# A change to a kernel

A Trainium2 kernel in raw Bass. Each change is traced through the code before it is run; then its result is given, and at the end why.

## The inputs

The reference program's inputs, by name, type and shape:

~~~text
x: float32 [64, 32, 128]
ctx_1024: float32 [64, 257, 128]
L0_xattn_Wv: float32 [128, 128]
L0_xattn_Wk: float32 [128, 128]
L0_xattn_Wq: float32 [128, 128]
L0_xattn_Wo: float32 [128, 128]
L0_xattn_bo: float32 [128]
L0_attn_W_dkv: float32 [128, 32]
L0_attn_W_uk: float32 [32, 512]
L0_attn_W_uv: float32 [32, 512]
L0_attn_W_dq: float32 [128, 64]
L0_attn_W_uq: float32 [64, 512]
L0_attn_W_qr: float32 [64, 256]
L0_attn_W_kr: float32 [128, 32]
L0_attn_W_out: float32 [512, 128]
L0_attn_idx_wq: float32 [128, 256]
L0_attn_idx_wk: float32 [128, 64]
L0_attn_idx_w: float32 [4]
L0_attn_raw_delta: float32 [16]
L0_ffn_w_router: float32 [8, 128]
L0_ffn_w_gate: float32 [8, 352, 128]
L0_ffn_w_up: float32 [8, 352, 128]
L0_ffn_w_down: float32 [8, 128, 352]
~~~

## The kernel

This version passes the check below. Parts that the changes do not touch are left out, as marked.

~~~python
import concourse.bass as bass
from concourse import mybir
from contextlib import ExitStack
import math
F32 = mybir.dt.float32
F32R = mybir.dt.float32r
I32 = mybir.dt.int32
ALU = mybir.AluOpType
ACT = mybir.ActivationFunctionType
AX = mybir.AxisListType
B, L, D = 64, 32, 128
S = 257
SP = 258
KC = 128
XH, XD = 16, 8
G = 4
T = B * L // 128
NH, DH, DR = 8, 64, 32
CKV, CQ = 32, 64
E, I = 8, 352
# ... lines 21 to 23 left out
TILES = (2 * B * L + E * 127) // 128
# ... lines 25 to 27 left out
def bc(ap, shape):
    return ap.broadcast_to(shape)
def f(ap):
# ... lines 31 to 37 stand in the diff
        def sb(name, shape, dt=F32, stack=held):
            return stack.enter_context(nc.sbuf_tensor(name, shape, dt))
        def sem(name):
            return held.enter_context(nc.semaphore(name))
        X = sb("X", [128, T, D])
        I128 = sb("I128", [128, 128])
        mean = sb("mean", [128, T])
        var = sb("var", [128, T])
        rstd = sb("rstd", [128, T])
# ... lines 47 to 55 stand in the diff
        BM = sb("BM", [128, 4])
        wrT = sb("wrT", [128, E])
        rank = sb("rank", [128, E])
        GW = sb("GW", [128, E * IP])
        UW = sb("UW", [128, E * IP])
        DW = sb("DW", [128, E * IC * D])
        RC = sb("RC", [128, routing.shape[1]])
        first = ExitStack()
        XL = sb("XL", [128, T, D], F32, first)
        XLT = sb("XLT", [128, T * 128], F32, first)
        CR = sb("CR", [128, 4, S], F32, first)
        KS = sb("KS", [128, 2, S], F32, first)
        V = sb("V", [KC, 4, 2, D], F32, first)
# ... lines 69 to 73 left out
        VLB = sb("VLB", [128, B, D], F32, first)
# ... lines 75 to 86 left out
        cpos, spos = sb("cpos", [128, 16], F32, first), sb("spos", [128, 16], F32, first)
        uqT = sb("uqT", [DH, NH, CQ], F32, first)
        ukT = sb("ukT", [DH, NH, CKV], F32, first)
        uvT = sb("uvT", [DH, NH, CKV], F32, first)
        woutS = PT[0:DH, :, :].rearrange("p a n -> p (a n)").rearrange("p (h d) -> p h d", h=NH)
        first.close()
# ... lines 93 to 117 stand in the diff
        xeT = sb("xeT", [128, T * 128])
        tk = sb("tk", [128, 6, T, E])
        tm = sb("tm", [128, 5, T])
# ... lines 121 to 126 left out
        before = sb("before", [128, E, E])
# ... lines 128 to 133 left out
        full, inner, tile_of, slot = (sb(n, [128, N2]) for n in ("full", "inner", "tile_of", "slot"))
        SA = sb("SA", [128, N2, 128])
        SE_ = sb("SE_", [128, N2, TILES])
        SV = sb("SV", [128, N2, 2, TILES])
# ... lines 138 to 146 left out
        PS = held.enter_context(nc.psum_tensor("PS", [128, 8, 512], F32))
        bank = [PS[:, i, :] for i in range(8)]
        in_x = [sem(f"in_x{n}") for n in range(4)]
        in_ident, in_sa, in_wqk, in_attn, in_moe, in_rot = (sem("in_" + n) for n in ("ident", "sa", "wqk", "attn", "moe", "rot"))
        in_ctx = [sem(f"in_ctx{j}") for j in range(4)]
        ln_step, std_ready, ln_out = sem("ln_step"), sem("std_ready"), sem("ln_out")
        x1_stats, x2_stats = sem("x1_stats"), sem("x2_stats")
# ... lines 154 to 158 left out
        absorbed, absorbed_out = sem("absorbed"), sem("absorbed_out")
        wqr_in = sem("wqr_in")
# ... lines 161 to 163 left out
        in_last, vl_proj, vl_copied, vl_stored, in_vl = (sem(n) for n in ("in_last", "vl_proj", "vl_copied", "vl_stored", "in_vl"))
        p_turned, pt_act, pt_dve, i_spread, r_turned, r_copied = (sem("p_turned"), sem("pt_act"), sem("pt_dve"),
            sem("i_spread"), sem("r_turned"), sem("r_copied"))
# ... lines 167 to 175 stand in the diff
            "gate_w", "up_w", "gate", "up", "silu", "hidden", "down", "ys", "summed", "out")}
        gathered = [sem(f"gathered{n}") for n in range(XRING)]
        scattered = [sem(f"scattered{n}") for n in range(YRING)]
        in_y = [sem(f"in_y{n}") for n in range(4)]
        stored = sem("stored")
        def owners_of(engine, own, s):
            _, got = nc.values_load_multi_w_load_instructions(offset[0:1, s:min(s + 4, TILES)], engines=[engine],
                                                              min_val=0, max_val=IP * (E - 1))
            own.extend(got)
        at = 0
        parts = {}
        for name, width in (("earlier", 128), ("ones", 128), ("tile_earlier", 128), ("per_expert", E), ("column", 128),
                            ("tile", TILES), ("spare", TILES), ("fills", T - 1), ("starts", T), ("row", N2), ("lower", E * E)):
# ... lines 189 to 198 stand in the diff
            def step(ins):
                ins.then_inc(ln_step, 1)
                done[0] += 1
                return done[0]
            half, dif, dev = lnt[:, 0, :], lnt[:, 1, :], lnt[:, 2, :]
            step(v.tensor_tensor(half, ST[:, :, 1], ST[:, :, 4], ALU.add))
# ... lines 205 to 220 left out
        def _(sp):
# ... lines 222 to 228 left out
            for dst, src in ((WqS, wq), (WkS, wk), (WvS, wv), (WoS, wo), (HM, head_mask)):
                sp.dma_start(dst[:, :], src).then_inc(in_wqk, 16)
            sp.dma_start(boB[:, :], bc(bo.unsqueeze(0), [128, D])).then_inc(in_wqk, 16)
            def load_ctx(k, j):
                if not isinstance(k, int) or k >= 4:
                    sp.wait_ge(v_proj, k - 3)
                sp.dma_start(CR[:, j, :], ctxT[:, bass.ds(k * S, S)]).then_inc(in_ctx[j], 16)
            for j in range(4):
                load_ctx(j, j)
# ... lines 238 to 245 stand in the diff
            for n in range(4):
                own = v_last[16 * n:16 * n + 16, :].unsqueeze(0)
                sp.dma_start(VLB[:, 16 * n:16 * n + 16, :], bc(own, [128, 16, D])).then_inc(in_vl, 16)
            for j in range(4):
                load_ctx(4 + j, j)
            sp.dma_start(GW[:, :], w_gate).then_inc(in_moe, 16)
            sp.dma_start(UW[:, :], w_up).then_inc(in_moe, 16)
            sp.dma_start(DW[:, :], w_down).then_inc(in_moe, 16)
# ... lines 254 to 274 left out
        def _(g):
# ... lines 276 to 281 left out
            def last_key(k, j):
# ... lines 283 to 285 left out
                own = VLB[:, bass.ds(k, 1), :].rearrange("p b (g d) -> p (b g) d", g=G)
                g.tensor_tensor(PL[:, j % 2, :, :], own, bc(PR[:, j % 2, :, S - 1:S], [128, G, L]), ALU.mult).then_inc(last_ready, 1)
            def spread_inverses(k, j):
# ... lines 289 to 291 left out
                shape = [128, G, 4, XD]
                g.tensor_tensor(RI[:, j % 2, :, :].rearrange("p g (h d) -> p g h d", d=XD), bc(BM[:, :].unsqueeze(1).unsqueeze(3), shape),
                                bc(rinv[:, :].unsqueeze(2).unsqueeze(3), shape), ALU.mult).then_inc(i_spread, 1)
            def sum_heads(k, j, unit):
# ... lines 296 to 302 left out
                g.tensor_tensor(OT[:, L * j:L * j + L], O2[:, 0, :], O2[:, 1, :], ALU.add).then_inc(o_summed, 1)
            def step(k, j, unit, last=False):
                last_key(k, j)
                spread_inverses(k, j)
                if not last:
# ... lines 308 to 315 stand in the diff
            g.wait_ge(ln_out, T)
            for n in range(4):
                s = slice(4 * n, 4 * n + 4)
                g.tensor_tensor(X[:, s, :], X[:, s, :], bc(boB[:, :].unsqueeze(1), [128, 4, D]), ALU.add).then_inc(x_biased, 1)
            g.wait_ge(q_scaled, 4)
            g.wait_ge(in_vl, 64)
            for k in range(4):
                step(k, k, 0)
            with g.Fori(1, T - 1) as i:
                for j in range(4):
                    step(4 * i + j, j, i)
# ... lines 327 to 349 stand in the diff
                g.tensor_tensor(SV[:, s, 1, :], SE_[:, s, :],
                                bc(WT[:, n, :].unsqueeze(2), [128, T, TILES]), ALU.mult).then_inc(c["weighed"], 1)
# ... lines 352 to 354 left out
            def gather(s):
                g.indirect_dma_start(XG[:, s % XRING, :], None, x_table[:, :],
                                     bass.IndirectOffsetOnAxis(IDX[:, s:s + 1], 0)).then_inc(gathered[s % XRING], 16)
# ... lines 358 to 369 left out
        def _(a):
# ... lines 371 to 401 left out
            def exps(k, j):
# ... lines 403 to 406 left out
                for gr in range(G):
                    a.wait_ge(max_ready, 4 * k + gr + 1)
                    src, bias = bank[gr][:, 0:S], nmax[:, gr:gr + 1]
# ... lines 410 to 415 left out
            def step(k, j, last=False):
                if not last or k + 1 < B:
                    exps(k + 1, j + 1)
                turned_copy(k)
                if not last or k + 3 < B:
                    k_copy(k + 3, j + 3)
                if not last or k + 2 < B:
                    v_copy(k + 2, (j + 2) % 4)
# ... lines 424 to 428 left out
            for k in range(4):
                step(k, k)
            with a.Fori(1, T - 1) as i:
                for j in range(4):
# ... lines 433 to 485 stand in the diff
                a.activation(xeT[:, 512 * n:512 * n + 512], bank[n][:, :], ACT.Copy).then_inc(c["xeT"], 1)
            for n in range(4):
                copied(n)
            a.wait_ge(c["pair"], 1)
            a.activation(WT[:, 0, :], tm[:, 4, :], ACT.Sigmoid, scale=-1.0).then_inc(c["w_out"], 1)
            a.activation(WT[:, 1, :], tm[:, 4, :], ACT.Sigmoid).then_inc(c["w_out"], 1)
            a.wait_ge(c["totals"], 1)
            a.activation(TOT[:, :], bank[6][:, 0:128], ACT.Copy).then_inc(c["tot_out"], 1)
# ... lines 494 to 503 left out
            own = []
# ... lines 505 to 520 left out
        def _(v):
# ... lines 522 to 581 left out
            def residual(unit):
                v.wait_ge(wo_done, unit + 1)
                xt = X[:, bass.ds(unit, 1), :].rearrange("p t d -> p (t d)")
# ... lines 585 to 587 left out
            def step(k, j, unit, last=False):
                invert_sums(k, j)
                if not last or k + 1 < B:
                    maxima(k + 1)
                if not isinstance(k, int) or k >= 1:
                    own_blocks(k - 1)
                if j == 1 and (not isinstance(unit, int) or unit >= 1):
                    residual(unit - 1)
                turned_copy(k)
# ... lines 597 to 604 left out
            with v.Fori(1, T - 1) as i:
                for j in range(4):
                    step(4 * i + j, j, i)
            for k in range(B - 4, B):
                step(k, k % 4, T - 1, True)
            own_blocks(B - 1)
# ... lines 611 to 710 stand in the diff
                v.tensor_scalar(xe[:, t, :], X[:, t, :], mean[:, t:t + 1], rstd[:, t:t + 1], ALU.subtract, ALU.mult).then_inc(c["xe"], 1)
            n = [0]
            def did(ins):
                n[0] += 1
                ins.then_inc(c["tk"], 1)
                return n[0]
            def small_step(ins):
                v.wait_ge(c["tk"], did(ins))
# ... lines 719 to 817 left out
        def _(t):
            t.wait_ge(in_ident, 16)
            def turn_x(n):
                for m in range(4):
                    t.wait_ge(ln_out, 4 * n + m + 1)
                    ins = t.transpose(bank[n][:, 128 * m:128 * m + 128], XL[:, 4 * n + m, :], I128[:, :])
# ... lines 824 to 831 left out
            for n in range(1, 4):
                turn_x(n)
# ... lines 834 to 840 stand in the diff
                t.wait_ge(v_copied, 2)
                for h in range(NH):
                    hp, r = h // 2, h % 2
                    ins = t.matmul(bank[6][32 * hp:32 * hp + 32, 128 * r:128 * r + 128], uvT[:, h, :], woutS[:, h, :], start=True, stop=True)
                ins.then_inc(absorbed, 1)
# ... lines 846 to 854 left out
            def project_values(k, j):
# ... lines 856 to 859 left out
                for ch in range(2):
                    ins = t.matmul(bank[6][:, D * ch:D * ch + D], CR[:, j, KC * ch:KC * ch + KC], WvS[:, :], start=True, stop=True)
                ins.then_inc(v_proj, 1)
            def score(k, j):
# ... lines 864 to 867 left out
                for gr in range(G):
                    rows = slice(32 * gr, 32 * gr + 32)
# ... lines 870 to 898 left out
            def step(k, j, unit, last=False):
                if not last or k + 1 < B:
                    score(k + 1, j + 1)
                if not isinstance(k, int) or k >= 1:
                    if last and j == 2:
                        t.wait_ge(x1_ready, unit)
                    weigh(k - 1, (j - 1) % 4)
                    if j == 1 and (not isinstance(unit, int) or unit >= 1):
                        project_out(unit - 1)
                    turn_inverses(k - 1, (j - 1) % 4)
                turn(k, j, 0)
                turn(k, j, 1)
                if not last or k + 2 < B:
                    project_values(k + 2, (j + 2) % 4)
                if not last or k + 3 < B:
                    project_keys(k + 3, j + 3, unit)
# ... lines 915 to 921 left out
            for k in range(4):
                if k == 0:
                    t.wait_ge(absorbed_out, 2)
                step(k, k, 0)
            with t.Fori(1, T - 1) as i:
                for j in range(4):
                    step(4 * i + j, j, i)
            for k in range(B - 4, B):
# ... lines 930 to 1011 stand in the diff
                    ins = t.matmul(bank[4][:, E * m:E * m + E], xeT[:, 128 * m:128 * m + 128], wrT[:, :], start=True, stop=True)
                ins.then_inc(c["logits"], 1)
            for n in range(4):
                for m in range(4):
                    t.wait_ge(c["xe"], 4 * n + m + 1)
                    ins = t.transpose(bank[n][:, 128 * m:128 * m + 128], xe[:, 4 * n + m, :], I128[:, :])
                ins.then_inc(c["turned"], 1)
# ... lines 1019 to 1028 left out
            for q in range(N2):
# ... lines 1030 to 1034 left out
                ins = t.matmul(bank[7][:, 128:128 + 2 * TILES], SA[:, q, :], SV[:, q, :, :].rearrange("p a s -> p (a s)"),
# ... lines 1036 to 1073 left out
def kernel(x, ctx_1024, L0_xattn_Wv, L0_xattn_Wk, L0_xattn_Wq, L0_xattn_Wo, L0_xattn_bo, L0_attn_W_dkv, L0_attn_W_uk,
# ... lines 1075 to 1086 left out
    rows = (np.arange(2)[None, :, None] * B * L + np.arange(T)[None, None, :] * 128 + p[:, None, None] - 2 * B * L).reshape(128, N2)
    routing = np.concatenate([
# ... lines 1089 to 1094 left out
        same(128 * np.arange(1, T)), same(128 * np.arange(T)), rows.astype(np.float32),
        same((np.arange(E)[None, :] < np.arange(E)[:, None]).astype(np.float32)),
    ], axis=1)
    arrays = {
        "x": a(x).reshape(B * L, D),
        "ctxT": a(ctx_1024).transpose(2, 0, 1).reshape(D, B * S),
# ... lines 1101 to 1107 stand in the diff
        "w_uvT": a(L0_attn_W_uv).reshape(CKV, NH, DH).transpose(2, 1, 0),
        "w_qr": a(L0_attn_W_qr).reshape(CQ, NH, DR),
        "w_out": a(L0_attn_W_out).reshape(NH, DH, D).transpose(1, 0, 2),
        "raw_delta": a(L0_attn_raw_delta),
# ... lines 1112 to 1125 left out
    aps = {n: nc.dram_tensor(n, v.shape, mybir.dt.from_np(v.dtype), kind="ExternalInput").ap() for n, v in arrays.items()}
    aps["out"] = nc.dram_tensor("out", (B * L, D), F32, kind="ExternalOutput").ap()
    aps["v_last"] = nc.dram_tensor("v_last", (B, D), F32, kind="Internal").ap()
    aps["x_table"] = nc.dram_tensor("x_table", (B * L, D), F32, kind="Internal").ap()
# ... lines 1130 to 1133 left out
~~~

## The check

Each version is built for the chip and then run in the instruction-level simulator with its race detector on. The run must end, and the outputs must be finite and agree with the reference within bounds. A version can fail by a data race, a semaphore race, a deadlock, NaN or inf, wrong values, a read of memory that it has not written, or a refusal by the build. The simulator fills memory that was never written with NaN and refuses most reads of bytes that still belong to an earlier tile.

## Change 1, to the kernel above

~~~diff
--- before.py
+++ after.py
@@ -31,7 +31,7 @@
     return ap.bitcast(F32)
 def counts(value):
     return not isinstance(value, int) or value > 0
-def build(nc, x, ctxT, ctx_last, v_last, wq, wk, wv, wo, bo, w_dq, w_kv, w_uqT, w_ukT, w_uvT, w_qr, w_out, raw_delta,
+def build(nc, x, ctxT, ctx_last, v_last, wq, wk, wv, wo, bo, w_dqT, w_kv, w_uqT, w_ukT, w_uvT, w_qr, w_out, raw_delta,
           w_router, w_gate, w_up, w_down, ident, head_mask, cos_pos, sin_pos, own_sequence, expert_rank, routing, x_table, y_table, out):
     held = ExitStack()
     with held:
@@ -47,9 +47,12 @@
         std = sb("std", [128, T])
         ST = sb("ST", [128, T, 6])
         lnt = sb("lnt", [128, 4, T])
-        WkvS = sb("WkvS", [128, CKV + DR])
-        WdqS = sb("WdqS", [128, CQ])
+        WdqT = sb("WdqT", [CQ, 128])
         WA = sb("WA", [CQ, NH, 2, 32])
+        WQK = sb("WQK", [128, 2, NH + 1, 32])
+        KB = sb("KB", [128, 2, 4, 2, 32])
+        CKB = sb("CKB", [128, 3, 2, 132])
+        shift = sb("shift", [128, T])
         Wvo = sb("Wvo", [128, 2, D])
         cosT = sb("cosT", [128, 16])
         sinT = sb("sinT", [128, 16])
@@ -93,25 +96,20 @@
         second = ExitStack()
         xl = sb("xl", [128, 2, 128], F32, second)
         xlT = sb("xlT", [128, 2, 128], F32, second)
-        cqT = sb("cqT", [CQ, 2, 128], F32, second)
-        RR = sb("RR", [128, 2, 9, 32], F32, second)
-        AB = sb("AB", [128, 2, 9, 32], F32, second)
-        EX = sb("EX", [128, 2, 9, 32], F32, second)
-        LG = sb("LG", [128, 2, 9, 32], F32, second)
-        SPL = sb("SPL", [128, 2, 9, 2, 16], F32, second)
-        MC = sb("MC", [128, 2, 9, 2, 16], F32, second)
-        MS = sb("MS", [128, 2, 9, 2, 16], F32, second)
-        TT = sb("TT", [128, 2, 10, 2, 32], F32, second)
-        XT = sb("XT", [128, 2, 5, 128], F32, second)
-        SS = sb("SS", [128, 2, 8, 32], F32, second)
-        SD = sb("SD", [128, 2, 8, 32], F32, second)
-        SE = sb("SE", [128, 2, 8, 32], F32, second)
-        SN = sb("SN", [128, 2, 8, 32], F32, second)
-        PTb = sb("PTb", [128, 2, 8, 32], F32, second)
-        CKB = sb("CKB", [128, 2, 4, 32], F32, second)
-        nm8 = sb("nm8", [128, 2, 8], F32, second)
-        s8 = sb("s8", [128, 2, 8], F32, second)
-        r8 = sb("r8", [128, 2, 8], F32, second)
+        AB = sb("AB", [128, 18, 32], F32, second)
+        EX = sb("EX", [128, 18, 32], F32, second)
+        LG = sb("LG", [128, 18, 32], F32, second)
+        SPL = sb("SPL", [128, 18, 2, 16], F32, second)
+        MC = sb("MC", [128, 18, 2, 16], F32, second)
+        MS = sb("MS", [128, 18, 2, 16], F32, second)
+        TT = sb("TT", [128, 2, 18, 2, 32], F32, second)
+        XT = sb("XT", [128, 2, 4, 4, 32], F32, second)
+        SD = sb("SD", [128, 16, 32], F32, second)
+        SE = sb("SE", [128, 2, 2, 128], F32, second)
+        PTb = sb("PTb", [128, 2, 2, 128], F32, second)
+        nm = sb("nm", [128, 16], F32, second)
+        inv = sb("inv", [128, 2, 2, 4], F32, second)
+        ON = sb("ON", [128, 2, 2, 4, 32], F32, second)
         OS = sb("OS", [128, 2, 2, 128], F32, second)
         second.close()
         xe = sb("xe", [128, T, 128])
@@ -167,9 +165,9 @@
         pv_done, o_masked, o_halved, o_summed, wo_done, x1_ready = (sem("pv_done"), sem("o_masked"), sem("o_halved"),
             sem("o_summed"), sem("wo_done"), sem("x1_ready"))
         b = {n: sem("b_" + n) for n in (
-            "xl", "turned", "xlT", "cqT", "kv", "q", "rr", "abs", "exp", "ln", "copied", "sp", "mc", "ms",
-            "rot", "dup", "T", "xt_a", "xt_v", "s", "ss", "max", "sub", "se", "sum", "inv", "norm", "pt", "pv",
-            "os", "o", "x2", "pe_ready", "kr", "ckv", "blocks")}
+            "zeroed", "shift", "xl", "turned", "xlT", "qkv", "abs", "exp", "ln", "copied", "blocks", "sp", "mc", "ms", "rot",
+            "T_first", "T_keys", "T_second", "xt_first", "keys", "xt_second", "s", "max", "sub", "se", "pt", "pt_out",
+            "pv", "inv", "on", "os", "o", "x2")}
         c = {n: sem("c_" + n) for n in (
             "xe", "turned", "xeT", "logits", "tk", "pair", "counted", "totals", "tot_out", "placed", "step", "steps",
             "owners", "chosen", "valued", "weighed", "listed", "ids", "w_out", "x_stored", "xg_turned", "xg_copied",
@@ -189,10 +187,9 @@
             parts[name] = RC[:, at:at + width]
             at += width
         PAIRS = T // 2
-        def first_of(i, s):
-            return 2 * i + s + 1
-        def second_of(i, s):
-            return 2 * i + s - 1
+        qkv = PS[:, 1:4, 0:384].rearrange("p b (c n) -> p b c n", c=2)
+        by_bank = lambda ap: ap.rearrange("p (b g) d -> p b (g d)", b=3)
+        weighted = PS[:, 6:8, 0:264].rearrange("p s (r n) -> p s r n", r=2)
         LN_STEPS = 8
         def finish_norm(v, n):
             done = [LN_STEPS * n]
@@ -238,8 +235,8 @@
             for dst, src in ((uqT[:, :, :], w_uqT), (ukT[:, :, :], w_ukT), (uvT[:, :, :], w_uvT), (woutS, w_out)):
                 sp.dma_start(dst, src).then_inc(in_attn, 16)
             sp.dma_start(WA[:, :, 1, :], w_qr).then_inc(wqr_in, 16)
-            sp.dma_start(WkvS[:, :], w_kv).then_inc(in_attn, 16)
-            sp.dma_start(WdqS[:, :], w_dq).then_inc(in_attn, 16)
+            sp.dma_start(WQK[:, :, NH, :], w_kv.rearrange("p (c d) -> p c d", c=2)).then_inc(wqr_in, 16)
+            sp.dma_start(WdqT[:, :], w_dqT).then_inc(wqr_in, 16)
             sp.wait_ge(vl_copied, 1)
             sp.dma_start(v_last, VL[:, :]).then_inc(vl_stored, 16)
             sp.wait_ge(vl_stored, 16)
@@ -308,8 +305,12 @@
                     mask_queries(k + 4, j)
                 if not isinstance(k, int) or k >= 1:
                     sum_heads(k - 1, (j - 1) % 4, unit - (j == 0))
+            g.memset(KB[:, :, :, :, :], 0.0).then_inc(b["zeroed"], 1)
             g.wait_ge(in_wqk, 96)
             g.wait_ge(in_rot, 64)
+            for n in range(3):
+                g.tensor_tensor(CKB[:, n, :, 128:132], bc(BM[:, :].unsqueeze(1), [128, 2, 4]),
+                                bc(BM[:, :].unsqueeze(1), [128, 2, 4]), ALU.mult).then_inc(b["zeroed"], 1)
             g.wait_ge(q_scaled, 1)
             for j in range(4):
                 mask_queries(j, j)
@@ -327,23 +328,16 @@
             for k in range(B - 4, B):
                 step(k, k % 4, T - 1, True)
             sum_heads(B - 1, 3, T - 1)
-            def first_stage(i):
-                for s in range(2):
-                    w = first_of(i, s)
-                    g.wait_ge(b["ckv"], w)
-                    if counts(w - 2):
-                        g.wait_ge(b["pv"], w - 2)
-                    g.tensor_tensor(CKB[:, s, :, :], bc(TT[:, s, 8, 0, :].unsqueeze(1), [128, 4, 32]),
-                                    bc(BM[:, :].unsqueeze(2), [128, 4, 32]), ALU.mult).then_inc(b["blocks"], 1)
-                for s in range(2):
-                    w = first_of(i, s)
-                    g.wait_ge(b["sp"], w)
-                    full = [128, 9, 2, 16]
-                    g.tensor_tensor(MS[:, s, :, :, :], SPL[:, s, :, :, :], bc(sinT[:, :].unsqueeze(1).unsqueeze(1), full), ALU.mult).then_inc(b["ms"], 1)
-            g.wait_ge(in_rot, 64)
-            first_stage(0)
-            with g.Fori(1, PAIRS) as i:
-                first_stage(i)
+            def blocks(n):
+                g.wait_ge(b["copied"], n + 1)
+                if n >= 3:
+                    g.wait_ge(b["pv"], n - 2)
+                shape = [128, 2, 4, 32]
+                own = TT[:, n % 2, :, 0, :].rearrange("p (s h) d -> p s h d", s=2)[:, :, NH, :]
+                g.tensor_tensor(CKB[:, n % 3, :, 0:128].rearrange("p s (j d) -> p s j d", j=4), bc(own.unsqueeze(2), shape),
+                                bc(BM[:, :].unsqueeze(1).unsqueeze(3), shape), ALU.mult).then_inc(b["blocks"], 1)
+            for n in range(PAIRS):
+                blocks(n)
             def value(n):
                 s = slice(n * N2 // 2, (n + 1) * N2 // 2)
                 g.tensor_tensor(SV[:, s, 0, :], SE_[:, s, :], bc(row_of[:, s].unsqueeze(2), [128, N2 // 2, TILES]), ALU.mult).then_inc(c["valued"], 1)
@@ -433,53 +427,85 @@
                     step(4 * i + j, j)
             for k in range(B - 4, B):
                 step(k, k % 4, True)
+            a.wait_ge(absorbed, 3)
+            a.activation(WQK[:, :, 0:NH, :].rearrange("p c h d -> p h c d"),
+                         bank[0][:, :].rearrange("p (h c d) -> p h c d", h=NH, c=2), ACT.Copy).then_inc(absorbed_out, 1)
             root(a, 1)
             a.add_instruction(mybir.InstLoadActFuncSet(name=nc.get_next_instruction_name(), act_func_set_id=6, ins=[], outs=[]))
-            def normed_turned(i):
+            a.wait_ge(b["shift"], 1)
+            a.wait_ge(b["zeroed"], 1)
+            def normed(n):
+                if n >= 1:
+                    a.wait_ge(b["turned"], n)
                 for s in range(2):
-                    a.wait_ge(b["turned"], first_of(i, s))
-                    a.activation(xlT[:, s, :], bank[s][:, 0:128], ACT.Copy).then_inc(b["xlT"], 1)
-            def softmax_exp(i):
-                for s in range(2):
-                    a.wait_ge(b["sub"], second_of(i, s))
-                    a.activation(SE[:, s, :, :], SD[:, s, :, :], ACT.Exp, scale=(DH + DR) ** -0.5).then_inc(b["se"], 1)
-            def softplus_exp(i):
-                for s in range(2):
-                    w = first_of(i, s)
-                    q = bank[2 + s][:, :].rearrange("p (h c d) -> p h c d", c=2, d=32)
-                    a.wait_ge(b["q"], w)
-                    a.activation(RR[:, s, 0:8, :], q[:, :, 1, :], ACT.Copy).then_inc(b["rr"], 1)
-                    a.wait_ge(b["rr"], w)
-                    a.wait_ge(b["kr"], w)
-                    a.activation(AB[:, s, :, :], RR[:, s, :, :], ACT.Abs).then_inc(b["abs"], 1)
-                    a.wait_ge(b["abs"], w)
-                    a.activation(EX[:, s, :, :], AB[:, s, :, :], ACT.Exp, scale=-1.0).then_inc(b["exp"], 1)
-            def softplus_log(i):
-                for s in range(2):
-                    w = first_of(i, s)
-                    a.wait_ge(b["exp"], w)
-                    a.activation(LG[:, s, :, :], EX[:, s, :, :], ACT.Ln, bias=1.0).then_inc(b["ln"], 1)
-                for s in range(2):
-                    q = bank[2 + s][:, :].rearrange("p (h c d) -> p h c d", c=2, d=32)
-                    a.activation(TT[:, s, 0:8, 0, :], q[:, :, 0, :], ACT.Copy).then_inc(b["copied"], 1)
-            def rotated(i):
-                for s in range(2):
-                    a.wait_ge(b["T"], first_of(i, s))
-                    a.activation(XT[:, s, 0:4, :].rearrange("p a n -> p (a n)"), bank[2 + s][:, :], ACT.Copy).then_inc(b["xt_a"], 1)
-            def step(i, before=True, after=True):
-                if before:
-                    softmax_exp(i)
-                softplus_exp(i)
-                if after:
-                    normed_turned(i + 1)
-                softplus_log(i)
-                rotated(i)
-            normed_turned(0)
-            step(0, before=False)
-            with a.Fori(1, PAIRS - 1) as i:
-                step(i)
-            step(PAIRS - 1, after=False)
-            softmax_exp(PAIRS)
+                    m = 2 * n + s
+                    ins = a.activation(xl[:, s, :], X[:, m, :], ACT.Identity, bias=shift[:, m:m + 1], scale=rstd[:, m:m + 1])
+                ins.then_inc(b["xl"], 1)
+            def normed_turned(n):
+                a.wait_ge(b["turned"], n + 1)
+                if n >= 1:
+                    a.wait_ge(b["qkv"], n)
+                a.activation(xlT[:, :, :].rearrange("p s n -> p (s n)"), bank[0][:, 0:256], ACT.Copy).then_inc(b["xlT"], 1)
+            def softplus_exp(n):
+                a.wait_ge(b["qkv"], n + 1)
+                a.activation(by_bank(AB[:, :, :]), qkv[:, :, 1, :], ACT.Abs).then_inc(b["abs"], 1)
+                a.wait_ge(b["abs"], n + 1)
+                a.activation(EX[:, :, :], AB[:, :, :], ACT.Exp, scale=-1.0).then_inc(b["exp"], 1)
+            def softplus_log(n):
+                a.wait_ge(b["exp"], n + 1)
+                if n >= 1:
+                    a.wait_ge(b["sp"], n)
+                a.activation(LG[:, :, :], EX[:, :, :], ACT.Ln, bias=1.0).then_inc(b["ln"], 1)
+            def latent_copy(n):
+                if n >= 2:
+                    a.wait_ge(b["T_second"], n - 1)
+                    a.wait_ge(b["blocks"], n - 1)
+                a.activation(TT[:, n % 2, :, 0, :].rearrange("p (b g) d -> p b g d", b=3),
+                             qkv[:, :, 0, :].rearrange("p b (g d) -> p b g d", g=6), ACT.Copy).then_inc(b["copied"], 1)
+            def turned_queries(n, s):
+                a.wait_ge(b["T_second" if s else "T_first"], n + 1)
+                if n >= 1:
+                    a.wait_ge(b["s"], n)
+                a.activation(XT[:, s, :, :, :].rearrange("p j n q -> p n j q"), bank[4][:, :].rearrange("p (n j q) -> p n j q", n=4, j=4),
+                             ACT.Copy).then_inc(b["xt_second" if s else "xt_first"], 1)
+            def turned_keys(n):
+                a.wait_ge(b["T_keys"], n + 1)
+                for r in range(2):
+                    rows = slice(64 * r, 64 * r + 64)
+                    own = KB[rows, :, :, r, :].rearrange("p s j k -> p (s j) k")
+                    ins = a.activation(own, bank[0][rows, 256:512].rearrange("p (m k) -> p m k", k=32), ACT.Copy)
+                ins.then_inc(b["keys"], 1)
+            def softmax_exp(n):
+                a.wait_ge(b["sub"], n + 1)
+                if n >= 1:
+                    a.wait_ge(b["pt"], n)
+                a.activation(SE[:, :, :, :].rearrange("p s r m -> p (s r m)"), SD[:, :, :].rearrange("p m k -> p (m k)"),
+                             ACT.Exp, scale=(DH + DR) ** -0.5).then_inc(b["se"], 1)
+            def probs_turned(n):
+                a.wait_ge(b["pt"], n + 1)
+                if n >= 1:
+                    a.wait_ge(b["pv"], n)
+                a.activation(PTb[:, :, :, :].rearrange("p s r q -> p (s r q)"), bank[5][:, :], ACT.Copy).then_inc(b["pt_out"], 1)
+            for n in range(-2, PAIRS + 2):
+                if 0 <= n - 2:
+                    probs_turned(n - 2)
+                if n + 2 < PAIRS:
+                    normed(n + 2)
+                if 0 <= n + 1 < PAIRS:
+                    softplus_exp(n + 1)
+                if 0 <= n < PAIRS:
+                    turned_queries(n, 0)
+                    turned_keys(n)
+                if 0 <= n + 1 < PAIRS:
+                    softplus_log(n + 1)
+                if 0 <= n < PAIRS:
+                    turned_queries(n, 1)
+                if 0 <= n + 1 < PAIRS:
+                    latent_copy(n + 1)
+                if 0 <= n - 1 < PAIRS:
+                    softmax_exp(n - 1)
+                if n + 2 < PAIRS:
+                    normed_turned(n + 2)
             root(a, 2)
             def copied(n):
                 a.wait_ge(c["turned"], n + 1)
@@ -611,100 +637,57 @@
             residual(T - 1)
             v.wait_ge(x1_stats, 2 * T)
             finish_norm(v, 1)
-            def normed_tiles(i):
+            v.scalar_tensor_tensor(out=shift[:, :], in0=mean[:, :], scalar=-1.0, in1=rstd[:, :], op0=ALU.mult, op1=ALU.mult).then_inc(b["shift"], 1)
+            def rotate(n):
+                v.wait_ge(b["ln"], n + 1)
+                v.wait_ge(b["copied"], n + 1)
+                v.scalar_tensor_tensor(out=SPL[:, :, :, :].rearrange("p (b g) a d -> p b (g a d)", b=3), in0=qkv[:, :, 1, :], scalar=0.0,
+                                       in1=by_bank(LG[:, :, :]), op0=ALU.max, op1=ALU.add).then_inc(b["sp"], 1)
+                v.wait_ge(b["sp"], n + 1)
+                halves = SPL[:, :, :, :].rearrange("p g a d -> p (g a) d")
+                full = [128, 36, 16]
+                v.tensor_tensor(MC[:, :, :, :].rearrange("p g a d -> p (g a) d"), halves, bc(cosT[:, :].unsqueeze(1), full), ALU.mult).then_inc(b["mc"], 1)
+                v.tensor_tensor(MS[:, :, :, :].rearrange("p g a d -> p (g a) d"), halves, bc(sinT[:, :].unsqueeze(1), full), ALU.mult).then_inc(b["ms"], 1)
+                v.wait_ge(b["mc"], n + 1)
+                v.wait_ge(b["ms"], n + 1)
+                if n >= 2:
+                    v.wait_ge(b["T_second"], n - 1)
+                v.tensor_tensor(TT[:, n % 2, :, 1, 0:16], MC[:, :, 0, :], MS[:, :, 1, :], ALU.subtract).then_inc(b["rot"], 1)
+                v.tensor_tensor(TT[:, n % 2, :, 1, 16:32], MS[:, :, 0, :], MC[:, :, 1, :], ALU.add).then_inc(b["rot"], 1)
+            def normalise(n):
+                v.wait_ge(b["pv"], n + 1)
+                v.reciprocal(inv[:, :, :, :], weighted[:, :, :, 128:132]).then_inc(b["inv"], 1)
+                v.wait_ge(b["inv"], n + 1)
+                v.tensor_tensor(ON[:, :, :, :, :], weighted[:, :, :, 0:128].rearrange("p s r (j d) -> p s r j d", j=4),
+                                bc(inv[:, :, :, :].unsqueeze(4), [128, 2, 2, 4, 32]), ALU.mult).then_inc(b["on"], 1)
+                v.wait_ge(b["on"], n + 1)
+                if n >= 1:
+                    v.wait_ge(b["o"], n)
+                v.transpose(OS[:, :, :, :].rearrange("p s r n -> p (s r n)"), ON[:, :, :, :, :].rearrange("p s r j d -> p (s r j d)")).then_inc(b["os"], 1)
+            def centred_scores(n):
+                v.wait_ge(b["s"], n + 1)
+                sc = bank[5][:, :].rearrange("p (m k) -> p m k", k=32)
+                v.tensor_reduce(nm[:, :], sc, AX.X, ALU.max).then_inc(b["max"], 1)
+                v.wait_ge(b["max"], n + 1)
+                if n >= 1:
+                    v.wait_ge(b["se"], n)
+                v.tensor_tensor(SD[:, :, :], sc, bc(nm[:, :].unsqueeze(2), [128, 16, 32]), ALU.subtract).then_inc(b["sub"], 1)
+            def residual2(n):
+                v.wait_ge(b["o"], n + 1)
+                own = X[:, 2 * n:2 * n + 2, :]
+                v.tensor_tensor(own, PS[:, 6:8, 264:392], own, ALU.add).then_inc(b["x2"], 1)
+                v.wait_ge(b["x2"], n + 1)
                 for s in range(2):
-                    t = 2 * i + s
-                    v.tensor_scalar(xl[:, s, :], X[:, bass.ds(t, 1), :].rearrange("p t d -> p (t d)"),
-                                    mean[:, bass.ds(t, 1)], rstd[:, bass.ds(t, 1)], ALU.subtract, ALU.mult).then_inc(b["xl"], 1)
-            def centred_scores(i):
-                for s in range(2):
-                    w = second_of(i, s)
-                    v.wait_ge(b["s"], w)
-                    for r in range(2):
-                        v.transpose(SS[:, s, 4 * r:4 * r + 4, :].rearrange("p h k -> p (h k)"), bank[4 + 2 * r + s][:, 0:128]).then_inc(b["ss"], 1)
-                    v.wait_ge(b["ss"], 2 * w)
-                    v.tensor_reduce(nm8[:, s, :], SS[:, s, :, :], AX.X, ALU.max).then_inc(b["max"], 1)
-                    v.wait_ge(b["max"], w)
-                    v.tensor_tensor(SD[:, s, :, :], SS[:, s, :, :], bc(nm8[:, s, :].unsqueeze(2), [128, 8, 32]), ALU.subtract).then_inc(b["sub"], 1)
-            def compressed(i):
-                for s in range(2):
-                    v.wait_ge(b["kv"], first_of(i, s))
-                    v.tensor_copy(cqT[:, s, :], bank[s][0:CQ, 128:256]).then_inc(b["cqT"], 1)
-            def keys_and_values(i):
-                for s in range(2):
-                    v.tensor_copy(RR[:, s, 8, :], bank[s][:, 256 + CKV:256 + CKV + DR]).then_inc(b["kr"], 1)
-                    v.tensor_copy(TT[:, s, 8:10, 0, :], bc(bank[s][:, 256:256 + CKV].unsqueeze(1), [128, 2, 32])).then_inc(b["ckv"], 1)
-            def probabilities(i):
-                for s in range(2):
-                    w = second_of(i, s)
-                    v.wait_ge(b["se"], w)
-                    v.tensor_reduce(s8[:, s, :], SE[:, s, :, :], AX.X, ALU.add).then_inc(b["sum"], 1)
-                    v.wait_ge(b["sum"], w)
-                    v.reciprocal(r8[:, s, :], s8[:, s, :]).then_inc(b["inv"], 1)
-                    v.wait_ge(b["inv"], w)
-                    v.tensor_tensor(SN[:, s, :, :], SE[:, s, :, :], bc(r8[:, s, :].unsqueeze(2), [128, 8, 32]), ALU.mult).then_inc(b["norm"], 1)
-                    v.wait_ge(b["norm"], w)
-                    v.transpose(PTb[:, s, :, :].rearrange("p h k -> p (h k)"), SN[:, s, :, :].rearrange("p h k -> p (h k)")).then_inc(b["pt"], 1)
-            def weighted_turned(i):
-                for s in range(2):
-                    v.wait_ge(b["pv"], second_of(i, s))
-                    v.transpose(OS[:, s, :, :].rearrange("p r n -> p (r n)"), bank[4 + s][:, 256:512]).then_inc(b["os"], 1)
-            def rotate(i):
-                for s in range(2):
-                    w = first_of(i, s)
-                    v.wait_ge(b["ln"], w)
-                    v.scalar_tensor_tensor(out=SPL[:, s, :, :, :].rearrange("p h a d -> p h (a d)"), in0=RR[:, s, :, :], scalar=0.0,
-                                           in1=LG[:, s, :, :], op0=ALU.max, op1=ALU.add).then_inc(b["sp"], 1)
-                for s in range(2):
-                    v.wait_ge(b["sp"], first_of(i, s))
-                    full = [128, 9, 2, 16]
-                    v.tensor_tensor(MC[:, s, :, :, :], SPL[:, s, :, :, :], bc(cosT[:, :].unsqueeze(1).unsqueeze(1), full), ALU.mult).then_inc(b["mc"], 1)
-                for s in range(2):
-                    w = first_of(i, s)
-                    v.wait_ge(b["mc"], w)
-                    v.wait_ge(b["ms"], w)
-                    v.tensor_tensor(TT[:, s, 0:9, 1, 0:16], MC[:, s, :, 0, :], MS[:, s, :, 1, :], ALU.subtract).then_inc(b["rot"], 1)
-                    v.tensor_tensor(TT[:, s, 0:9, 1, 16:32], MS[:, s, :, 0, :], MC[:, s, :, 1, :], ALU.add).then_inc(b["rot"], 1)
-                    v.wait_ge(b["rot"], 2 * w)
-                    v.tensor_copy(TT[:, s, 9, 1, :], TT[:, s, 8, 1, :]).then_inc(b["dup"], 1)
-            def residual2(i):
-                for s in range(2):
-                    v.wait_ge(b["o"], second_of(i, s))
-                    xt = X[:, bass.ds(2 * i + s - 2, 1), :].rearrange("p t d -> p (t d)")
-                    v.tensor_tensor(xt, bank[6 + s][:, 128:256], xt, ALU.add).then_inc(b["x2"], 1)
-                for s in range(2):
-                    v.wait_ge(b["x2"], second_of(i, s))
-                    xt = X[:, bass.ds(2 * i + s - 2, 1), :].rearrange("p t d -> p (t d)")
-                    v.bn_stats(ST[:, bass.ds(2 * i + s - 2, 1), :].rearrange("p t s -> p (t s)"), xt).then_inc(x2_stats, 1)
-            def rotated_keys(i):
-                for s in range(2):
-                    v.wait_ge(b["T"], first_of(i, s))
-                    v.tensor_copy(XT[:, s, 4, :], bank[4 + s][:, 128:256]).then_inc(b["xt_v"], 1)
-            def step(i, before=True, after=True):
-                keys_and_values(i)
-                if after:
-                    normed_tiles(i + 1)
-                if before:
-                    centred_scores(i)
-                    probabilities(i)
-                if before:
-                    weighted_turned(i)
-                rotate(i)
-                if after:
-                    compressed(i + 1)
-                if before:
-                    residual2(i)
-                rotated_keys(i)
-            normed_tiles(0)
-            compressed(0)
-            step(0, before=False)
-            with v.Fori(1, PAIRS - 1) as i:
-                step(i)
-            step(PAIRS - 1, after=False)
-            centred_scores(PAIRS)
-            probabilities(PAIRS)
-            weighted_turned(PAIRS)
-            residual2(PAIRS)
+                    v.bn_stats(ST[:, 2 * n + s, :], X[:, 2 * n + s, :]).then_inc(x2_stats, 1)
+            for n in range(PAIRS + 2):
+                if n < PAIRS:
+                    rotate(n)
+                if 0 <= n - 2:
+                    normalise(n - 2)
+                if 0 <= n - 1 < PAIRS:
+                    centred_scores(n - 1)
+                if 0 <= n - 2:
+                    residual2(n - 2)
             v.wait_ge(x2_stats, T)
             finish_norm(v, 2)
             for t in range(T):
@@ -834,7 +817,7 @@
                 project_queries(n - 1)
             project_queries(3)
             def absorb():
-                t.wait_ge(in_attn, 16 * 6)
+                t.wait_ge(in_attn, 16 * 4)
                 for h in range(NH):
                     ins = t.matmul(bank[5][0:CQ, 32 * h:32 * h + 32], uqT[:, h, :], ukT[:, h, :], start=True, stop=True)
                 ins.then_inc(absorbed, 1)
@@ -930,82 +913,100 @@
                 step(k, k % 4, T - 1, True)
             weigh(B - 1, 3)
             turn_inverses(B - 1, 3)
+            t.wait_ge(wqr_in, 48)
+            t.wait_ge(absorbed_out, 2)
+            t.matmul(bank[0][:, :], WdqT[:, :], WA[:, :, :, :].rearrange("p h c d -> p (h c d)"), start=True, stop=True).then_inc(absorbed, 1)
             project_out(T - 1)
-            t.wait_ge(wqr_in, 16)
             t.wait_ge(x1_ready, T)
-            def turn_normed(i):
+            t.wait_ge(absorbed_out, 3)
+            def turn_normed(n):
+                t.wait_ge(b["xl"], n + 1)
+                if n >= 2:
+                    t.wait_ge(b["keys"], n - 1)
                 for s in range(2):
-                    t.wait_ge(b["xl"], first_of(i, s))
-                    t.transpose(bank[s][:, 0:128], xl[:, s, :], I128[:, :]).then_inc(b["turned"], 1)
-            def latent_scores(i):
+                    ins = t.transpose(bank[0][:, 128 * s:128 * s + 128], xl[:, s, :], I128[:, :])
+                ins.then_inc(b["turned"], 1)
+            def queries_and_keys(n):
+                t.wait_ge(b["xlT"], n + 1)
+                if n >= 1:
+                    t.wait_ge(b["sp"], n)
+                    t.wait_ge(b["copied"], n)
+                for s, first, last, bk, col in ((0, 0, 6, 1, 0), (0, 6, 9, 2, 0), (1, 0, 3, 2, 96), (1, 3, 9, 3, 0)):
+                    ins = t.matmul(qkv[:, bk - 1, :, col:col + 32 * (last - first)], xlT[:, s, :],
+                                   WQK[:, :, first:last, :].rearrange("p c h d -> p c (h d)"), start=True, stop=True)
+                ins.then_inc(b["qkv"], 1)
+            def turn_queries(n, s):
+                if s == 0:
+                    t.wait_ge(b["rot"], 2 * n + 2)
+                    t.wait_ge(b["copied"], n + 1)
+                    if n >= 1:
+                        t.wait_ge(b["xt_second"], n)
+                else:
+                    t.wait_ge(b["xt_first"], n + 1)
+                for m in range(4):
+                    src = TT[:, n % 2, 9 * s + 2 * m:9 * s + 2 * m + 2, :, :].rearrange("p h c d -> p (h c d)")
+                    ins = t.transpose(bank[4][:, 128 * m:128 * m + 128], src, I128[:, :])
+                ins.then_inc(b["T_second" if s else "T_first"], 1)
+            def turn_keys(n):
+                if n + 1 < PAIRS:
+                    t.wait_ge(b["xlT"], n + 2)
                 for s in range(2):
-                    w = second_of(i, s)
-                    t.wait_ge(b["xt_a"], w)
-                    t.wait_ge(b["xt_v"], w)
-                    t.sem_inc(b["pe_ready"], 1)
+                    src = TT[:, n % 2, 9 * s + NH, :, :].rearrange("p c d -> p (c d)")
+                    for r in range(2):
+                        ins = t.matmul(bank[0][64 * r:64 * r + 64, 256 + 128 * s:384 + 128 * s], src, I128[:, :], start=True, stop=True)
+                ins.then_inc(b["T_keys"], 1)
+            def latent_scores(n):
+                t.wait_ge(b["xt_second"], n + 1)
+                t.wait_ge(b["keys"], n + 1)
+                if n >= 1:
+                    t.wait_ge(b["pt_out"], n)
+                for s in range(2):
                     for j in range(4):
-                        for r in range(2):
-                            rows, q = slice(64 * r, 64 * r + 64), slice(32 * j, 32 * j + 32)
-                            ins = t.matmul(bank[4 + 2 * r + s][32 * j:32 * j + 32, 0:128],
-                                           XT[rows, s, 4, q], XT[rows, s, 0:4, q], start=True, stop=True)
-                    ins.then_inc(b["s"], 1)
-            def compress(i):
+                        dst = bank[5][:, 256 * s:256 * s + 256].rearrange("p (r m) -> p r m", r=2)[:, :, 32 * j:32 * j + 32]
+                        ins = t.matmul(dst, XT[:, s, j, :, :].rearrange("p n q -> p (n q)"),
+                                       KB[:, s, j, :, :].rearrange("p r k -> p (r k)"), start=True, stop=True)
+                ins.then_inc(b["s"], 1)
+            def turn_probs(n):
+                t.wait_ge(b["se"], n + 1)
                 for s in range(2):
-                    t.wait_ge(b["xlT"], first_of(i, s))
-                    t.matmul(bank[s][0:CQ, 128:256], WdqS[:, :], xlT[:, s, :], start=True, stop=True)
-                    t.matmul(bank[s][:, 256:256 + CKV + DR], xlT[:, s, :], WkvS[:, :], start=True, stop=True).then_inc(b["kv"], 1)
-            def queries(i):
+                    for r in range(2):
+                        ins = t.transpose(bank[5][:, 256 * s + 128 * r:256 * s + 128 * r + 128], SE[:, s, r, :], I128[:, :])
+                ins.then_inc(b["pt"], 1)
+            def weigh_compressed(n):
+                t.wait_ge(b["pt_out"], n + 1)
+                t.wait_ge(b["blocks"], n + 1)
+                if n >= 1:
+                    t.wait_ge(b["x2"], n)
                 for s in range(2):
-                    t.wait_ge(b["cqT"], first_of(i, s))
-                    t.matmul(bank[2 + s][:, :], cqT[:, s, :], WA[:, :, :, :].rearrange("p h c d -> p (h c d)"),
-                             start=True, stop=True).then_inc(b["q"], 1)
-            def weigh_compressed(i):
+                    for r in range(2):
+                        ins = t.matmul(bank[6 + s][:, 132 * r:132 * r + 132], PTb[:, s, r, :], CKB[:, n % 3, s, :], start=True, stop=True)
+                ins.then_inc(b["pv"], 1)
+            def latent_out(n):
+                t.wait_ge(b["os"], n + 1)
                 for s in range(2):
-                    t.wait_ge(b["blocks"], second_of(i, s))
-                    t.wait_ge(b["pt"], second_of(i, s))
                     for r in range(2):
-                        probs = PTb[:, s, 4 * r:4 * r + 4, :].rearrange("p h q -> p (h q)")
-                        ins = t.matmul(bank[4 + s][:, 256 + 128 * r:384 + 128 * r], probs,
-                                       CKB[:, s, :, :].rearrange("p j d -> p (j d)"), start=True, stop=True)
-                    ins.then_inc(b["pv"], 1)
-            def latent_out(i):
-                for s in range(2):
-                    t.wait_ge(b["os"], second_of(i, s))
-                    for r in range(2):
-                        ins = t.matmul(bank[6 + s][:, 128:256], OS[:, s, r, :], Wvo[:, r, :], start=(r == 0), stop=(r == 1))
-                    ins.then_inc(b["o"], 1)
-            def turn_rotated(i):
-                for s in range(2):
-                    t.wait_ge(b["dup"], first_of(i, s))
-                    t.wait_ge(b["copied"], first_of(i, s))
-                    for n in range(5):
-                        src = TT[:, s, 2 * n:2 * n + 2, :, :].rearrange("p h c d -> p (h c d)")
-                        dst = bank[2 + s][:, 128 * n:128 * n + 128] if n < 4 else bank[4 + s][:, 128:256]
-                        ins = t.transpose(dst, src, I128[:, :])
-                    ins.then_inc(b["T"], 1)
-            def step(i, before=True, after=True):
-                if before:
-                    latent_scores(i)
-                if after:
-                    turn_normed(i + 1)
-                queries(i)
-                if before:
-                    weigh_compressed(i)
-                if after:
-                    compress(i + 1)
-                if before:
-                    latent_out(i)
-                turn_rotated(i)
-            turn_normed(0)
-            compress(0)
-            step(0, before=False)
-            with t.Fori(1, PAIRS - 1) as i:
-                step(i)
-            step(PAIRS - 1, after=False)
-            latent_scores(PAIRS)
-            weigh_compressed(PAIRS)
-            latent_out(PAIRS)
-            t.wait_ge(b["x2"], T)
+                        ins = t.matmul(bank[6 + s][:, 264:392], OS[:, s, r, :], Wvo[:, r, :], start=(r == 0), stop=(r == 1))
+                ins.then_inc(b["o"], 1)
+            t.wait_ge(b["zeroed"], 4)
+            for n in range(-2, PAIRS + 2):
+                if 0 <= n - 2:
+                    weigh_compressed(n - 2)
+                if 0 <= n + 1 < PAIRS:
+                    queries_and_keys(n + 1)
+                if 0 <= n - 1 < PAIRS:
+                    latent_scores(n - 1)
+                if 0 <= n < PAIRS:
+                    turn_queries(n, 0)
+                    turn_keys(n)
+                if 0 <= n - 2:
+                    latent_out(n - 2)
+                if 0 <= n < PAIRS:
+                    turn_queries(n, 1)
+                if n + 2 < PAIRS:
+                    turn_normed(n + 2)
+                if 0 <= n - 1 < PAIRS:
+                    turn_probs(n - 1)
+            t.wait_ge(b["x2"], PAIRS)
             def route(n):
                 t.wait_ge(c["xeT"], n + 1)
                 for m in range(4 * n, 4 * n + 4):
@@ -1101,7 +1102,7 @@
         "ctx_last": a(ctx_1024)[:, S - 1, :].T,
         "wq": a(L0_xattn_Wq).T, "wk": a(L0_xattn_Wk).T, "wv": a(L0_xattn_Wv).T, "wo": a(L0_xattn_Wo).T,
         "bo": a(L0_xattn_bo),
-        "w_dq": a(L0_attn_W_dq),
+        "w_dqT": a(L0_attn_W_dq).T,
         "w_kv": np.concatenate([a(L0_attn_W_dkv), a(L0_attn_W_kr)], axis=1),
         "w_uqT": a(L0_attn_W_uq).reshape(CQ, NH, DH).transpose(2, 1, 0),
         "w_ukT": a(L0_attn_W_uk).reshape(CKV, NH, DH).transpose(2, 1, 0),
~~~

### Trace

1. The hunks, in order.
- `w_dq` becomes `w_dqT`, transposed on the host.
- Held SBUF: `WdqT`, `WQK`, `KB`, `CKB` [128,3,2,132] and `shift` replace `WkvS` and `WdqS`.
- The `second` buffers are reshaped; `nm`, `inv`, `ON` are new.
- The `b` semaphores are renamed.
- Views `qkv` (banks 1 to 3, columns 0:384) and `weighted` (banks 6 and 7, columns 0:264).
- SP: two loads move from `in_attn` to `wqr_in`.
- GpSimd: `KB` memset, `CKB` mask columns, `blocks`.
- ScalarE, VectorE, TensorE: unrolled pipelines over `PAIRS` = 8 (T = 16), one fold matmul into `bank[0]`; the `in_attn` wait becomes 64.

2. DMA counts. `in_attn` receives four printed loads, 64, which matches `16 * 4`. `wqr_in` receives three, and `t.wait_ge(wqr_in, 48)` asks for all of them. Both counts agree.

3. The fold matmul. `WdqT` [64,128] against `WA` [64,512] gives [128,512], one bank. Is `bank[0]` free? ScalarE's `exps` and VectorE's `maxima` read it for k = 63; TensorE has passed `turn(63, ...)` and `weigh(B - 1, 3)` before, whose waits are left out. `absorbed` takes two printed increments at most in `absorb`; the second and the copies raising `absorbed_out` to 2 are left out, while `t.wait_ge(absorbed_out, 2)` of the passing code agrees with 2. The fold then makes 3, ScalarE copies into `WQK[:, :, 0:NH, :]`, and `t.wait_ge(absorbed_out, 3)` precedes `turn_normed(0)`, the next write of `bank[0]`.

4. First writers. `KB` is zeroed and ScalarE waits `zeroed >= 1`. The three later increments come from the same engine, after it; TensorE waits for all 4. `CKB[..., 128:132]` is written for three slots, `0:128` by `blocks(n)`, awaited through `blocks >= n+1`. `shift` is awaited by ScalarE. Its producer reads `mean` and `rstd` straight after `finish_norm(v, 1)`, with no wait of its own. The Trainium skill, "VectorE: DVE Perf Modes", states that a same-engine read after a write needs a semaphore. The removed `normed_tiles(0)` stood at this same place, read the same two buffers and carried no wait, so no wait leaves with it; the tail of `finish_norm` is left out and decides this.

5. Deadlock, first trips. TensorE n=-2: `turn_normed(0)` needs `xl>=1` from ScalarE n=-2 `normed(0)`; `normed_turned(0)` follows. ScalarE n=-1: `normed(1)`, then `softplus_exp(0)` needs `qkv>=1`, the first thing TensorE does at n=-1. `latent_copy(0)`, then `normed_turned(1)` needs `turned>=2`, given. TensorE n=0: `queries_and_keys(1)` needs `xlT>=2`, `sp>=1`, `copied>=1`, all available; `turn_queries(0,0)` needs `rot>=2` from `rotate(0)`. ScalarE n=0 reaches `turned_queries(0,0)`, so `xt_first>=1` arrives.

6. Deadlock, middle trip n=4. TensorE `weigh_compressed(2)` needs `pt_out>=3` (ScalarE's first act at n=4, after `turn_probs(2)` of trip 3) and `x2>=2` (VectorE trip 3). VectorE trip 4: `rotate(4)` needs `ln>=5` from ScalarE trip 3; `normalise(2)` needs `pv>=3`; `centred_scores(3)` needs `s>=4`; `residual2(2)` needs `o>=3` from `latent_out(2)`, which needs `os>=3`, earlier on VectorE. `turn_probs(3)` needs `se>=4`, ScalarE trip 4 after `sub>=4`; `normed_turned(6)` follows `turn_normed(6)`, issued before `turn_probs`. No cycle. Last trips: n=9 runs only index 7; final counts are `x2` 8 and `x2_stats` 16, matching both final waits.

7. `bank[0]`. The Trainium skill, "PSUM — Partial Sum Buffer", states that two engines in one bank and quadrant collide even on disjoint columns. The users are `turn_normed`, `normed_turned`, `turn_keys`, `turned_keys`. `turn_keys(n)` waits `xlT >= n+2`, the read of pair n+1. `turn_normed(n+2)` waits `keys >= n+1`. `turned_keys(n)` runs after `T_keys`, and the next TensorE write is that guarded `turn_normed(n+2)`. At n=7 `turn_keys` skips the wait, but `queries_and_keys(7)` awaited `xlT>=8`. `turn_normed(1)` has no `keys` wait: is `normed_turned(0)` finished? Trip -1 begins with `queries_and_keys(0)`, waiting `xlT>=1`, which orders it.

8. Banks 1 to 3. Readers of pair n: Abs, the latent copy, the VectorE `scalar_tensor_tensor`. VectorE waits `ln` and `copied`, so both ScalarE reads are complete; the Abs of n+1 follows `qkv>=n+2`, which followed `sp>=n+1`. Two matmuls share bank 2 with `start=True` on disjoint columns; neither accumulates. Group order: bank 1 holds s0 heads 0 to 5, bank 2 s0 6 to 8 then s1 0 to 2, bank 3 s1 3 to 8, so index `9*s+h` holds.

9. Banks 4 to 7. Bank 4 alternates through `xt_first` and `xt_second`. Bank 5: `latent_scores(n)` waits `pt_out>=n`; `turn_probs` waits `se`, downstream of `sub`. Banks 6 and 7: `weigh_compressed` waits `x2>=n`; `latent_out` waits `os`, downstream of `on`; each bank's group opens with `start=(r == 0)`. The later `a.activation(TOT...)` and routing writes follow `x2>=8`.

10. SBUF overwrites without a direct wait.
- `AB` of pair n+1: the Exp of n read it; `qkv>=n+2` follows `sp>=n+1`, `ln`, `exp`.
- `EX`: same chain through `ln>=n+1`.
- `SPL`, `MC`, `MS` in `rotate(n+1)`: same-engine readers in `rotate(n)`. `mc` and `ms` were awaited, covering `SPL`. `MC(n+1)` overwrites what the two `rot` operations read. `rotate(n+1)` waits `copied>=n+2`; `latent_copy(n+1)` follows `turned_queries(n,1)`, which awaited `T_second>=n+1`, after TensorE awaited `rot>=2n+2`. The chain holds.
- `KB` in `turned_keys(n)`: `turned_queries(n,0)` just before awaited `s>=n`.
- `nm`, `inv`, `ON`: `s>=n+1` follows `pt_out>=n`, hence `sub>=n`; `pv>=n+1` follows `x2>=n`, hence `on` and `os`.
- `TT` slot: `T_second>=n-1` is issued after `turn_keys(n-2)`; the Trainium skill, "TensorE: Matmul & The Clock Gate", states that matmuls end in program order.
- `xl` and others alias the `first` buffers; ScalarE starts after `shift`, which follows `residual(T - 1)`.

11. Values. `XT` rows are (head parity, c, d) and columns (n, q) per sequence j. `KB` is block-diagonal in r, so scores sit at partition (n,q), column (s,r,j,k). After Exp and transposition `PTb` has rows (j,k), columns (n,q). Against `CKB` the result is [(n,q), (j,d)] with sums in 128:132, given a 0/1 `BM`, whose content is left out. The 32-block transposition gives `OS` rows (n,d), columns (j,q), which matches `Wvo[:, r, :]` rows `32*hp` with `hp, r = h // 2, h % 2`. `cosT` applies per token partition, as `TT` has it. `x*rstd + shift` equals the former normalisation.

12. Legality. Each VectorE instruction has at most one PSUM input; GpSimd touches SBUF only. The `KB` view merges (s j) with strides 256 and 64, valid; `WQK` merges (h d), valid. Free dimensions number at most four (`ON`). Strided matmul outputs stay inside one bank. `turn_keys` writes partitions 0 and 64 with 64 columns, column tiles. Whether the builder limits two-dimensional matmul outputs the Trainium skill does not say. Held SBUF grows by about 7 KiB; `IP` and others are left out, so no total can be formed.

13. No fault follows from the printed lines. The riskiest new access is the shared use of `bank[0]`, closed by `t.wait_ge(b["keys"], n - 1)` and `t.wait_ge(b["xlT"], n + 2)`. Remaining doubt lies with the unseen tail of `finish_norm`, space and builder limits. The version is expected to pass.

Verdict before the run: it passes the check (chance of passing: 62 in 100).

### Result

The version passed the check. It also gave the right result on a Trainium2 chip.

## Why change 1 passed

A near version failed with a data race:

~~~text
PsumBankConflict: PSUM bank conflict (core 0): DVE READ(PS) and the earlier Activation READ(PS) both use PSUM bank 1, partitions 0-31, and nothing orders them: the earlier instruction is Activation instruction #472 and engine DVE is only synchronized with Activation instructions through #471.
Prior Instruction I-1158 : ACT Activation out=[dt.float32@TT_set:[[2304, 128], [64, 18], [1, 32]]] in=[dt.float32@PS_set+512:[[4096, 128], [512, 3], [1, 192]], 0, 1, 0] func=ActivationFunctionType.Copy  update:S[b_copied]++1
[cut]
~~~

From that version to this one:

~~~diff
--- before.py
+++ after.py
@@ -641,4 +641,5 @@
             def rotate(n):
                 v.wait_ge(b["ln"], n + 1)
+                v.wait_ge(b["copied"], n + 1)
                 v.scalar_tensor_tensor(out=SPL[:, :, :, :].rearrange("p (b g) a d -> p b (g a d)", b=3), in0=qkv[:, :, 1, :], scalar=0.0,
                                        in1=by_bank(LG[:, :, :]), op0=ALU.max, op1=ALU.add).then_inc(b["sp"], 1)
~~~

The tightest place is `qkv`, PSUM banks 1 to 3, which ScalarE and VectorE both read. The deciding rule is the one cited in step 7: two engines must not touch one bank and quadrant at once, even for two reads of disjoint columns. The message applies the same rule.

`latent_copy(n)` reads `qkv[:, :, 0, :]`, columns 0:192 of each bank, and increments `b["copied"]`. The `scalar_tensor_tensor` in `rotate(n)` reads `qkv[:, :, 1, :]`, columns 192:384. ScalarE issues `latent_copy` after `softplus_log`, so `v.wait_ge(b["ln"], n + 1)` covers the Abs read but not the copy. The line `v.wait_ge(b["copied"], n + 1)` covers it.

The near version lacks that line. Its message names I-1158, a Copy into `TT` from `PS_set+512` with steps `[512, 3], [1, 192]` that updates `b_copied`, which is `latent_copy`. DVE is synchronized through #471 and the copy is #472. This fits pair 0, where the Ln directly precedes the copy. The DVE read is cut from the message. The `scalar_tensor_tensor` in `rotate` is the only printed VectorE read of `qkv`, and the added wait stands directly before it. No chip run of the near version is shown; the page cited in step 7 measures such overlaps as status 1004 with mostly wrong reads.

The trace in hindsight. Step 8 decided it by quoting the waits on `ln` and `copied` before the VectorE read of `qkv`. Step 13 ranked `bank[0]` riskiest, while the near version broke on bank 1.

Step 3 is false in "the second and the copies ... are left out". The second `ins.then_inc(absorbed, 1)` is printed, after the `uvT` and `woutS` matmuls; the copies raising `absorbed_out` to 2 are left out.

Step 7 is false for the last two pairs in "the next TensorE write is that guarded `turn_normed(n+2)`", since `turn_normed` stops at pair 7. After `turned_keys(6)` the next write of `bank[0]` is `turn_keys(7)`, which is ordered by `t.wait_ge(b["keys"], n + 1)` in `latent_scores(6)`.

Steps 3, 4, 11 and 12 rested on left-out lines: the readers of `bank[0]` and `project_out`, the tail of `finish_norm`, the content of `BM`, and `IP`. The pass settles these doubts, along with space and builder limits, and the chip run confirms the values.

To carry over. When a change lets ScalarE and VectorE read the same PSUM bank, list every reader of that bank, disjoint columns included. Check that each wait reaches the other engine's last read of the bank, not an earlier instruction in its queue.
